# A change to a kernel

A Trainium2 kernel in raw Bass for eight cores. Each change is traced through the code before it is run; then its result is given, and at the end why.

## The inputs

From the reference program:

~~~python
kernel_name = 'mk_prb_d1_jaxref_2048_974eb0'
def setup_inputs(seed: int = 0):
    np.random.seed(seed)
    _w = jnp.asarray
    def _L0_attn_setup():
        import jax, jax.numpy as jnp
        import numpy as np
        NUM_HEADS = 16
        WINDOW = 128
        PERSIST = 16
        key = jax.random.key(seed)
        ks = jax.random.split(key, 6)
        B, S, D, L = (2, 2048, 2048, 512)
        sd = 1.0 / np.sqrt(D)
        sl = 1.0 / np.sqrt(L)
        return {'x': jax.random.normal(ks[0], (B, S, D), dtype=jnp.float32), 'Wq': jax.random.normal(ks[1], (D, D), dtype=jnp.float32) * sd, 'Wkv': jax.random.normal(ks[2], (D, L), dtype=jnp.float32) * sd, 'Wk': jax.random.normal(ks[3], (L, D), dtype=jnp.float32) * sl, 'Wv': jax.random.normal(ks[4], (L, D), dtype=jnp.float32) * sl, 'Wo': jax.random.normal(ks[5], (D, D), dtype=jnp.float32) * sd}
    _L0_attn_in = _L0_attn_setup()
    def _L0_ffn_setup():
        import jax, jax.numpy as jnp
        import numpy as np
        B, S, D, DFF = (4, 4096, 2048, 8192)
        CAPACITY_FACTOR = 0.5
        K = int(CAPACITY_FACTOR * S)
        key = jax.random.key(seed)
        ks = jax.random.split(key, 5)
        hidden_states = jax.random.normal(ks[0], (B, S, D), dtype=jnp.float32)
        router_weight = jax.random.normal(ks[1], (D,), dtype=jnp.float32) * 0.02
        router_bias = jnp.zeros((1,), dtype=jnp.float32)
        w1 = jax.random.normal(ks[2], (D, DFF), dtype=jnp.float32) * (1.0 / np.sqrt(D))
        b1 = jnp.zeros((DFF,), dtype=jnp.float32)
        w2 = jax.random.normal(ks[3], (DFF, D), dtype=jnp.float32) * (1.0 / np.sqrt(DFF))
        b2 = jnp.zeros((D,), dtype=jnp.float32)
        return {'hidden_states': hidden_states, 'router_weight': router_weight, 'router_bias': router_bias, 'w1': w1, 'b1': b1, 'w2': w2, 'b2': b2}
    _L0_ffn_in = _L0_ffn_setup()
    _d = {
        "L0_attn_x": _L0_attn_in["x"],
        "L0_attn_Wq": _L0_attn_in["Wq"],
        "L0_attn_Wkv": _L0_attn_in["Wkv"],
        "L0_attn_Wk": _L0_attn_in["Wk"],
        "L0_attn_Wv": _L0_attn_in["Wv"],
        "L0_attn_Wo": _L0_attn_in["Wo"],
        "L0_ffn_router_weight": _L0_ffn_in["router_weight"],
        "L0_ffn_router_bias": _L0_ffn_in["router_bias"],
        "L0_ffn_w1": _L0_ffn_in["w1"],
        "L0_ffn_b1": _L0_ffn_in["b1"],
        "L0_ffn_w2": _L0_ffn_in["w2"],
        "L0_ffn_b2": _L0_ffn_in["b2"],
    }
    _x0 = _d["L0_attn_x"]
    _d["L0_attn_x"] = jax.random.normal(jax.random.fold_in(jax.random.key(seed), 1), (16, 2048, 2048), dtype=_x0.dtype)
    del _x0
    return _d
~~~

## The kernel

This version passes the check below. Parts that the changes do not touch are left out, as marked.

~~~python
import numpy as np
import ml_dtypes
import concourse.bass as bass
import concourse.mybir as mybir
from concourse.bass_utils import run_bass_kernel_spmd
F32 = mybir.dt.float32
BF16 = mybir.dt.bfloat16
F16 = mybir.dt.float16
AF = mybir.ActivationFunctionType
ALU = mybir.AluOpType
AX = mybir.AxisListType
BF = ml_dtypes.bfloat16
NCORES = 8
BPC = 2
S = 2048
Dm = 2048
DFF = 8192
L = 512
H = 16
HD = 128
PER = 16
BLK = 512
NB = BPC * S // BLK
BPB = S // BLK
NS = BLK // 128
NIT = NS * H
N_IT = NB * NIT
FB = 1024
NFB = BPC * S // FB
FS = FB // 128
NT = BPC * S // 128
SCALE = float(1.0 / np.sqrt(HD))
BIG = 1.0e30
EPS = 1e-5
RT = 8
RS = 12
KS = 6
RB = 6
G_Q, G_KV, G_H = 0, 8, 10
N_GRP = 42
# ... lines 41 to 43 left out
WS_ID = {5: 0, 2: 1, 6: 2, 7: 3, 1: 4}
# ... lines 45 to 47 left out
NG = 4 * NFB
T_WK, T_WV, T_WO = 0, 4, 8
N_TILES = 24
def _build_masks():
    m = np.full((3, 128, 272), BIG, dtype=np.float32)
    r = np.arange(128)[:, None]
    j = np.arange(256)[None, :]
    m[0, :, :256][(j >= 128) & (j <= 128 + r)] = 0.0
    m[1, :, :256][(j <= 15) | ((j >= r + 1) & (j <= r + 128))] = 0.0
    m[2, :, :256][(j >= r + 1) & (j <= r + 128)] = 0.0
    m[2, :, 256:] = 0.0
    return m.astype(BF)
# ... lines 60 to 71 left out
        self.begin, self.end = [], []
# ... lines 73 to 100 left out
    def x_buffer(self, t):
        if t < FS:
            return t
        return (8, 9, 7, 4, 5, 6, 8, 9)[t - FS] if t < 2 * FS else 7
    def x_uses(self, t):
        return [i for i in range(t + 1) if self.x_buffer(i) == self.x_buffer(t)]
    def stored(self, v):
        return sum(self.casts[i] for i in range(v % 2, v + 1, 2))
    def q_stored(self, m):
        return max(p for p, (v, n, tb) in enumerate(self.pos) if tb == m // 2 and n < G_H)
class Second:
    def __init__(self):
        self.units = []
        self.index = {}
        self.ring = []
        self.ring_end = []
        self.ring_period = []
        self.first_tile = {}
        self.parts = {}
# ... lines 120 to 126 left out
        self.base += [(NB - 1, sl, pr) for pr in range(2) for sl in range(4)]
    def tiles(self, p, ids):
        n = len(self.ring)
        self.ring += ids
        self.ring_end += [None] * len(ids)
        self.ring_period += [p] * len(ids)
        return n
    def unit(self, key, engine, n):
        g = len(self.units)
        self.units.append(key)
        self.index[key] = g
        self.first_tile[g] = n
        self.n_evac[engine] += 1
        self.evac.append((engine, self.n_evac[engine]))
        return g
    def period(self, p):
        todo = []
        def out(m, subs):
            for sl in range(4):
                n = self.tiles(p, [T_WO + sl * 4 + r for r in range(4)])
                for s in subs:
                    g = self.unit(("wo", m, sl, s), "V", n)
                    todo.append((g, 0, 2))
                    todo.append((g, 1, 2))
                self.ring_end[n:n + 4] = [len(self.units)] * 4
        if 1 <= p < NB:
            out(p - 1, range(NS))
        if p + 1 < NB:
            for t in range(4):
                n = self.tiles(p, [T_WK + t])
                for j in range(4):
                    todo.append((self.unit(("k", p + 1, t * 4 + j), "A", n), 0, 1))
                self.ring_end[n] = len(self.units)
            for t in range(4):
                n = self.tiles(p, [T_WV + t])
                for s in range(NS):
                    todo.append((self.unit(("v", p + 1, t, s), "V", n), 0, 1))
                self.ring_end[n] = len(self.units)
        if p == NB - 1:
            out(p, (0, 1))
        if p == NB:
            out(p - 1, (2, 3))
        cost = {"wo": 8, "k": 4, "v": 4}
        if 0 <= p < NB:
            total = sum(cost[self.units[g][0]] for g, _, _ in todo)
            self.nslots[p] = NIT
            done = 0
            for part in todo:
                key = self.units[part[0]]
                c = cost[key[0]]
                first = 2 * H + 5 if key[:2] == ("wo", p) else 0
                begin = 2 * H if p == 0 else 0
                l = begin + int((done + c / 2) * (NIT - begin) / total)
                l = max(first, min(NIT - 1, l))
                self.parts.setdefault((p, l), []).append(part)
                done += c
        else:
            first = 0 if p < 0 else 4
            l = first - 1
            for part in todo:
                if part[1] == 0:
                    l += 1
                self.parts.setdefault((p, l), []).append(part)
            self.nslots[p] = l + 2
    def finished(self, slot):
        return [g for g, part, of in self.parts.get(slot, []) if part == of - 1]
def build():
    nc = bass.Bass("TRN2", target_bir_lowering=False)
    F = First()
    P = Second()
    U = P.index
    x_d = nc.dram_tensor("x", [BPC, S, Dm], F32, kind="ExternalInput").ap()
    wq_d = nc.dram_tensor("wq", [Dm, Dm], F32, kind="ExternalInput").ap()
    wkv_d = nc.dram_tensor("wkv", [Dm, L], F32, kind="ExternalInput").ap()
    wk_d = nc.dram_tensor("wk", [L, Dm], F32, kind="ExternalInput").ap()
    wv_d = nc.dram_tensor("wv", [L, Dm], F32, kind="ExternalInput").ap()
    wo_d = nc.dram_tensor("wo", [Dm, Dm], F32, kind="ExternalInput").ap()
    rw_d = nc.dram_tensor("rw", [Dm], F32, kind="ExternalInput").ap()
    rb_d = nc.dram_tensor("rb", [1], F32, kind="ExternalInput").ap()
    w1_d = nc.dram_tensor("w1", [Dm, DFF], F32, kind="ExternalInput").ap()
    b1_d = nc.dram_tensor("b1", [DFF], F32, kind="ExternalInput").ap()
    w2_d = nc.dram_tensor("w2", [DFF, Dm], F32, kind="ExternalInput").ap()
    b2_d = nc.dram_tensor("b2", [Dm], F32, kind="ExternalInput").ap()
    y_d = nc.dram_tensor("y", [BPC, S, Dm], F32, kind="ExternalOutput").ap()
    wt_d = nc.dram_tensor("wt", [N_TILES, 128, 4, 512], BF16).ap()
    w2s_d = nc.dram_tensor("w2s", [4, 7, 2, 2, 128, 4, 512], BF16).ap()
    xnT_d = nc.dram_tensor("xnT_d", [4, 128, 2, 4, 8, 128], F16).ap()
    h_d = nc.dram_tensor("h_d", [NFB, 32, 128, 2048], BF16).ap()
    q_d = nc.dram_tensor("q_d", [NFB, 128, H, 2, BLK], BF16).ap()
    kvl_d = nc.dram_tensor("kvl_d", [NFB, 128, 4, 2, BLK], BF16).ap()
    wr_d = nc.dram_tensor("wr_d", [N_GRP, 128, 2, 8, 256], BF16).ap()
    part_d = nc.dram_tensor("part_d", [NFB, 4, 128, FS, 512], F32).ap()
# ... lines 219 to 222 left out
    def att_source(t):
        if t < T_WV:
            w, r, c = wk_d, 0, t - T_WK
        elif t < T_WO:
            w, r, c = wv_d, 0, t - T_WV
        else:
            w, r, c = wo_d, (t - T_WO) % 4, (t - T_WO) // 4
        return w[r * 512:(r + 1) * 512,
                 c * 512:(c + 1) * 512].rearrange("(c p) n -> p c n", p=128)
    def group_source(n, half):
        if n < G_KV:
            w, c = wq_d, n
        elif n < G_H:
            w, c = wkv_d, n - G_KV
        else:
            w, c = w1_d, n - G_H
        return w[half * 1024:(half + 1) * 1024,
                 c * 256:(c + 1) * 256].rearrange("(c p) n -> p c n", p=128)
    _BASE = 16512
    def A(name, shape, dtype, offset):
        return nc.alloc_sbuf_tensor_at(name, shape, dtype, offset=_BASE + offset)
# ... lines 244 to 298 left out
    p_sb = [A("p_sb%d" % j, [128, 384], BF16, o_s + 768 * j) for j in range(4)]
    pT_sb = [A("pT_sb%d" % j, [128, 384], BF16, o_s + 3072 + 768 * j) for j in range(2)]
    kper = [A("kper%d" % j, [128, H, PER], BF16, o_s + 4608 + 512 * j) for j in range(2)]
    negmax = [A("negmax%d" % j, [128, 1], F32, o_s + 5632 + 32 * j) for j in range(4)]
    rsum = [A("rsum%d" % j, [128, 1], F32, o_s + 5760 + 32 * j) for j in range(4)]
    rinv = [A("rinv%d" % j, [128, 1], F32, o_s + 5888 + 32 * j) for j in range(4)]
    acc = A("acc", [128, 4, FS, 512], F32, o_z)
    hS = [A("hS%d" % j, [128, 8, 512], BF16, o_z + 65536 + 8192 * j) for j in range(2)]
    ring2 = [A("ring2_%d" % j, [128, 4, 512], BF16, o_z + 81920 + 4096 * j) for j in range(RS)]
    hT = [A("hT0", [128, 8, 2, 2, 512], BF16, o_z + 169984),
          A("hT1", [128, 8, 2, 2, 512], BF16, o_z + 131072)]
    base2 = [A("base2_%d" % j, [128, 2, 256], F32, o_s + 2048 * j) for j in range(3)]
    ps_f = [nc.alloc_psum_tensor("ps%d" % j, [128, 512], F32) for j in range(8)]
    ps_d, ps_s, ps_p, ps_o = ps_f[0:4], ps_f[4:6], ps_f[6], ps_f[7]
    def as_bf(ps):
        return ps[:].bitcast(BF16)
    def as_h(ps):
        return ps[:].bitcast(F16)
    def sem(name):
        return nc.alloc_semaphore(name)
    d_id, d_b1, d_mask, d_small = sem("d_id"), sem("d_b1"), sem("d_mask"), sem("d_small")
    v_set, g_zero, t_set, a_set = sem("v_set"), sem("g_zero"), sem("t_set"), sem("a_set")
    l_x = [sem("l_x%d" % j) for j in range(10)]
# ... lines 322 to 335 left out
    l_kvl = [sem("l_kvl%d" % j) for j in range(2)]
# ... lines 337 to 341 left out
    t_pT, a_pT, t_av, a_av = sem("t_pT"), sem("a_pT"), sem("t_av"), sem("a_av")
# ... lines 343 to 348 left out
    def x_rows(t):
        return x_d[t * 128 // S, t * 128 % S:t * 128 % S + 128, :]
    NPOS = len(F.pos)
    NV = len(F.visits)
    def f1_done(p, m):
        return 7 * p + F1_AT[m]
    A5, A2, A12, A21, A22, A11 = range(1, 7)
    V12, VY, V21, VU, V22, V11 = range(1, 7)
    def f1_event(p, i):
        return 6 * p + i
    def f1_bank(p, m):
        return ps_f[(F.slot[p] + F1_BANK[m]) % 8]
    def tr_bank(t, hf):
        return ps_f[(F.tr_slot[t] + hf) % 8]
# ... lines 363 to 376 left out
    def wait_bank_left(e, b):
        n = len(F.owner)
        wait_slot_free(e, max(i for i in range(n - 8, n) if i % 8 == b))
    def wait_results_stored(e, p):
        for j in range(2):
            e.wait_ge(st_h[j], 16 * len(range(j, p + 1, 2)))
    def wait_rows_loaded(e, t):
        e.wait_ge(l_x[F.x_buffer(t)], 16 * len(F.x_uses(t)))
    def wait_all_base_stored(e):
        for j in range(RB):
            e.wait_ge(st_part[j], 16 * len(range(j, len(P.base), RB)))
    evac_sem = {"V": v_d, "A": a_d}
    def wait_unit_evicted(e, g):
        engine, n = P.evac[g]
        e.wait_ge(evac_sem[engine], n)
    def wait_evicted(e, key):
        wait_unit_evicted(e, U[key])
    def wait_tile(e, n):
        e.wait_ge(l_ring[n % RT], 16 * (n // RT + 1))
    def f2_done(G, st, k):
        return 56 * G + 8 * st + k + 1
    def f2_added(G, st, k):
        uses = [F2_USES[m] for m in F2_ORDER]
        return 80 * G + 8 * sum(uses[:st]) + uses[st] * (k + 1)
    def f2_tile(G, st, D, ch):
        return 28 * G + 4 * st + 2 * D + ch
    S_AT = {7: 1, 1: 2, 6: 3, 2: 4, 5: 5}
    S_BUF = {7: 0, 1: 1, 6: 0, 2: 1, 5: 0}
    T_AT = {6: 1, 3: 2, 1: 3, 4: 4, 7: 5}
    WS_AT = {5: 1, 2: 1, 1: 2, 6: 3, 7: 3}
    B_ADD = [((1, 0), (1, 4), (1, 2)), ((0, 1), (1, 3), (1, 5)),
             ((0, 0), (2, 1), (2, 5)), ((1, 1), (2, 2), (3, 3))]
    def base_n(m, sl, s):
        return P.base.index((m, sl, s // 2))
    def slot_k(n):
        return n % KS
    def window(it):
        t = it // NIT % BPB * NS + it % NIT // H
        return t >= 1, t >= 2
    def columns(it):
        back, first = window(it)
        return slice(0 if back else 128, 272 if first else 256)
    def tensor_program(e):
        def setup():
            e.wait_ge(d_id, 48)
            e.wait_ge(d_small, 48)
            e.wait_ge(v_set, 1)
            e.transpose(as_bf(ps_f[0])[:, 0:16], stg_bf[:], id_bf[0:16, 0:16]).then_inc(t_set, 1)
            e.wait_ge(d_b1, 16)
            e.transpose(ps_f[1][:, 0:64], stg_f32[:], id_f32[0:64, 0:64]).then_inc(t_set, 1)
            e.matmul(ps_f[2][:, 0:1], ones_row[:], rb_sb[:], start=True,
                     stop=True).then_inc(t_set, 1)
        def transposes(t):
            e.wait_ge(a_xn, t + 1)
            src = xn0[t % 3] if t < FS else xn
            for hf in range(2):
                a = F.tr_slot[t] + hf
                if a >= 8:
                    wait_slot_free(e, a - 8)
                for c in range(8):
                    i = e.transpose(as_h(tr_bank(t, hf))[:, c * 128:(c + 1) * 128],
                                    src[:, 8 * hf + c, :], id_h[:])
                i.then_inc(t_tr, 1)
        def gate(t):
            e.wait_ge(v_tr, t + 1)
            e.wait_ge(a_tr, t + 1)
            if t == 0:
                e.wait_ge(a_set, 1)
            for c in range(16):
                src = (xr[t // FS][:, t % FS // 4, c // 8, t % 4, c % 8, :] if t < 2 * FS
                       else xnt[:, c // 8, c % 8, :])
                i = e.matmul(tr_bank(t, 0)[:, 0:1], src, rwT[:, c:c + 1],
                             start=(c == 0), stop=(c == 15))
            i.then_inc(t_gate, 1)
# ... lines 451 to 491 left out
        def ffn2(G, st):
# ... lines 493 to 496 left out
            for k in range(8):
                D, s = k // 4, k % 4
                if st > 0:
                    e.wait_ge(v_f2, f2_added(G, st - 1, k))
                elif G > 0:
                    e.wait_ge(v_f2, f2_added(G - 1, 6, k))
                elif k < 4:
                    wait_unit_evicted(e, len(P.units) - 4 + (k - len(P.units)) % 4)
                elif k < 6:
                    e.wait_ge(a_exp, N_IT)
                elif k == 6:
                    e.wait_ge(a_pT, N_IT)
                else:
                    e.wait_ge(a_av, N_IT)
                if k == 0 and st == 0:
                    e.wait_ge(l_hT[G % 2], 16 * (G // 2 + 1))
                if k == 0 and m in S_AT:
                    e.wait_ge(v_S, 5 * G + S_AT[m])
                out = ps_f[k][:].rearrange("p (h n) -> p h n", h=2)
                bias = G % 4 == 0 and m in (4, 3)
                if bias:
# ... lines 518 to 520 left out
                for c in range(8):
                    tile = f2_tile(G, st, D, c // 4)
                    if s == 0 and c % 4 == 0:
                        e.wait_ge(l_ring2[tile % RS], 16 * (tile // RS + 1))
                    i = e.matmul(ps_f[k][:], a[:, c, s * 128:(s + 1) * 128],
                                 ring2[tile % RS][:, c % 4, :],
                                 start=(c == 0 and m not in (6, 7) and not bias), stop=(c == 7),
                                 skip_group_check=m in (6, 7))
                i.then_inc(t_f2, 1)
        def dense(g, part, parts):
            key = P.units[g]
            kind, m = key[0], key[1]
            ps, n = ps_d[g % 4], P.first_tile[g]
            if part == 0:
                if g >= 4:
                    wait_unit_evicted(e, g - 4)
                else:
                    wait_bank_left(e, g)
            if kind == "k":
                j = key[2] % 4
                if j == 0:
                    wait_tile(e, n)
                if key[2] == 0:
                    e.wait_ge(l_kvl[m % 2], 16 * (m // 2 + 1))
                for c in range(4):
                    i = e.matmul(ps[:], ring[n % RT][:, c, j * 128:(j + 1) * 128],
                                 kvlatT[m % 2][:, c, :], start=(c == 0), stop=(c == 3))
            elif kind == "v":
                s = key[3]
                if s == 0:
                    wait_tile(e, n)
                for c in range(4):
                    i = e.matmul(ps[:], kvlatT[m % 2][:, c, s * 128:(s + 1) * 128],
                                 ring[n % RT][:, c, :], start=(c == 0), stop=(c == 3))
            else:
                sl, s = key[2], key[3]
                if sl == 0 and part == 0:
                    e.wait_ge(a_av, m * NIT + (s + 1) * H)
                for c in range(part * 8, part * 8 + 8):
                    if s % 2 == 0 and c % 4 == 0:
                        wait_tile(e, n + c // 4)
                    i = e.matmul(ps[:], qT[m % 2][:, c, s * 128:(s + 1) * 128],
                                 ring[(n + c // 4) % RT][:, c % 4, :],
                                 start=(c == 0), stop=(c == 15))
            if part == parts - 1:
                i.then_inc(t_d, 1)
        def scores(it):
            m, s, h = it // NIT, it % NIT // H, it % H
            b2 = it % 2
            if it % NIT == 0:
                e.wait_ge(l_q[m % 2], 16 * (m // 2 + 1))
                wait_evicted(e, ("k", m, 15))
            if it % (NIT * BPB) == 0:
                e.wait_ge(v_per, 2 * (m // BPB) + 1)
            if it >= 2:
                e.wait_ge(a_exp, it - 1)
            else:
                wait_bank_left(e, 4 + b2)
            back, first = window(it)
            q = qT[m % 2][:, h, s * 128:(s + 1) * 128]
            a, b = slot_k(m * NS + s + KS - 1), slot_k(m * NS + s)
            ps = ps_s[b2]
            if back and a < b:
                i = e.matmul(ps[:, 0:256].rearrange("p (s n) -> p s n", n=128), q,
                             kbuf[:, a:b + 1, h, :], start=True, stop=True)
            else:
                if back:
                    e.matmul(ps[:, 0:128], q, kbuf[:, a, h, :], start=True, stop=True)
                i = e.matmul(ps[:, 128:256], q, kbuf[:, b, h, :], start=True, stop=True)
            if first:
                i = e.matmul(ps[:, 256:272], q, kper[m // BPB][:, h, :],
                             start=True, stop=True)
            i.then_inc(t_sc, 1)
        def transpose_p(it):
            b4 = it % 4
            e.wait_ge(v_p, it + 1)
            if it >= 1:
                e.wait_ge(a_pT, it)
            else:
                wait_bank_left(e, 6)
            back, first = window(it)
            pT = as_bf(ps_p)
            for c in [0] * back + [1] + [2] * first:
                i = e.transpose(pT[:, c * 128:(c + 1) * 128],
                                p_sb[b4][:, c * 128:(c + 1) * 128], id_bf[:])
            i.then_inc(t_pT, 1)
        def attend(it):
            m, s, h = it // NIT, it % NIT // H, it % H
            if it % NIT == 0:
                wait_evicted(e, ("v", m, 3, NS - 1))
            if it % (NIT * BPB) == 0:
                e.wait_ge(v_per, 2 * (m // BPB) + 2)
            e.wait_ge(a_pT, it + 1)
            if it >= 1:
                e.wait_ge(a_av, it)
            else:
                wait_bank_left(e, 7)
            back, first = window(it)
            p = pT_sb[it % 2]
            hs = slice(h * 128, (h + 1) * 128)
            keys = [vbuf[:, slot_k(m * NS + s + KS - 1), hs], vbuf[:, slot_k(m * NS + s), hs],
                    vper[m // BPB][:, hs]]
            seen = [0] * back + [1] + [2] * first
            for c in seen:
                i = e.matmul(ps_o[:, 0:128], keys[c], p[:, c * 128:(c + 1) * 128],
                             start=(c == seen[0]), stop=(c == seen[-1]))
            i.then_inc(t_av, 1)
        setup()
        for t in range(FS):
            transposes(t)
            if t >= 1:
                gate(t - 1)
        gate(FS - 1)
        for p in range(NPOS):
            ffn1(p)
        for p, l in P.slots:
            it = p * NIT + l
            if 0 <= it < N_IT and p >= 0:
                scores(it)
            for g, part, parts in P.parts.get((p, l), []):
                dense(g, part, parts)
            if 0 <= it - 2 < N_IT and p >= 0:
                transpose_p(it - 2)
            if 0 <= it - 3 < N_IT and p >= 0:
                attend(it - 3)
        for G in range(NG):
            for st in range(7):
                ffn2(G, st)
    def vector_program(e):
# ... lines 650 to 652 left out
        def norm_stats(t):
            wait_rows_loaded(e, t)
            src = xs[F.x_buffer(t)]
            for k in range(4):
                e.bn_stats(bnst[t % 2][:, k * 6:(k + 1) * 6],
                           src[:, k * 512:(k + 1) * 512]).then_inc(v_bn, 1)
            e.wait_ge(v_bn, 4 * (t + 1))
            e.bn_aggr(mvar[t % 2][:], bnst[t % 2][:]).then_inc(v_mv, 1)
            e.wait_ge(v_mv, t + 1)
            e.tensor_scalar(vareps[:, t:t + 1], mvar[t % 2][:, 1:2], EPS, None,
                            ALU.add).then_inc(v_var, 1)
        def norm_coef(t):
            e.wait_ge(g_rstd, t + 1)
            e.scalar_tensor_tensor(s1c[:, t:t + 1], mvar[t % 2][:, 0:1], -1.0,
                                   rstd[:, t:t + 1], ALU.mult, ALU.mult).then_inc(v_s, 1)
            e.tensor_scalar(s0c[:, t:t + 1], rstd[:, t:t + 1], 1.0, None,
                            ALU.add).then_inc(v_s, 1)
        def evict_tr(t):
            if t < 2 * FS:
                e.wait_ge(t_tr, 2 * t + 1)
                dst = xr[t // FS][:, t % FS // 4, 0, t % 4, :, :]
            else:
                e.wait_ge(t_tr, 2 * t + 2)
                dst = xnt[:, 0, :, :]
            e.tensor_copy(dst, as_h(tr_bank(t, 0)).rearrange("p (c n) -> p c n", n=128)
                          ).then_inc(v_tr, 1)
        def weight_sum(v, i):
            x, out = wraw[v % 2], wsum[v % 2]
            if i == 0:
                e.wait_ge(l_w[v % 2], 32 * (v // 2 + 1))
                if v >= 2:
                    e.wait_ge(t_f1, f1_done(F.end[v - 2], 7))
                e.tensor_tensor(out[:, 0:2].rearrange("q i c n -> q c i n"),
                                x[:, 0].rearrange("q c (i n) -> q c i n", i=2),
# ... lines 687 to 798 left out
        e.tensor_scalar(gcol[:], tgate[:], 0.5, 0.5, ALU.mult, ALU.add).then_inc(v_gate, 1)
        e.tensor_scalar(ngcol[:], tgate[:], -0.5, -0.5, ALU.mult, ALU.add).then_inc(v_gate, 1)
        def evict(g):
            key = P.units[g]
            kind, m = key[0], key[1]
            ps = ps_d[g % 4]
            e.wait_ge(t_d, g + 1)
            if kind == "v":
                t, s = key[2], key[3]
                if m > 0 and s == 0:
                    e.wait_ge(t_av, (m - 1) * NIT + 2 * H + 4 * t + 4)
                i = e.tensor_copy(vbuf[:, slot_k(m * NS + s), t * 512:(t + 1) * 512], ps[:])
            else:
                sl, s = key[2], key[3]
                n = base_n(m, sl, s)
                e.wait_ge(l_base[n % RB], 16 * (n // RB + 1))
                r = m * NS + s
                i = e.scalar_tensor_tensor(base[n % RB][:, s % 2, :], base[n % RB][:, s % 2, :],
                                           s0c[:, r:r + 1], ps[:], ALU.mult, ALU.add)
            i.then_inc(v_d, 1)
        def persist(b):
            sk = slot_k(b * BPB * NS)
            wait_evicted(e, ("k", b * BPB, 15))
            e.tensor_copy(kper[b][:], kbuf[:, sk, :, 0:PER]).then_inc(v_per, 1)
            wait_evicted(e, ("v", b * BPB, 3, NS - 1))
            e.wait_ge(g_zero, 2)
            e.tensor_copy(vper[b][0:PER, :], vbuf[0:PER, sk, :]).then_inc(v_per, 1)
        def mask_max(it):
            m, s = it // NIT, it % NIT // H
            t = (m % BPB) * NS + s
            cols = columns(it)
            ps = ps_s[it % 2]
            e.wait_ge(t_sc, it + 1)
            e.tensor_tensor_reduce(ps[:, cols], ps[:, cols], masks_sb[:, min(t, 2), cols],
                                   1.0, 3.0e38, ALU.add, ALU.min,
                                   negmax[it % 4][:]).then_inc(v_max, 1)
        def invert(it):
            e.wait_ge(a_exp, it + 1)
            e.reciprocal(rinv[it % 4][:], rsum[it % 4][:]).then_inc(v_inv, 1)
        def normalize(it):
            b4 = it % 4
            e.wait_ge(v_inv, it + 1)
            p = p_sb[b4][:, columns(it)]
            e.tensor_scalar(p, p, rinv[b4][:], None, ALU.mult).then_inc(v_p, 1)
        before = []
        for p, l in P.slots:
            it = p * NIT + l
            if it == 0:
                wait_results_stored(e, NPOS - 1)
                for j in range(4):
                    e.memset(p_sb[j][:, 256:384], 0.0).then_inc(v_set, 1)
                e.wait_ge(d_mask, 48)
            for g in before:
                if P.evac[g][0] == "V":
                    evict(g)
            before = P.finished((p, l))
            if p >= 0 and l == 0 and p % BPB == 0 and p < NB:
                persist(p // BPB)
            if p >= 0 and 0 <= it < N_IT:
                mask_max(it)
            if p >= 0 and 0 <= it - 1 < N_IT:
                invert(it - 1)
            if p >= 0 and 0 <= it - 1 < N_IT:
                normalize(it - 1)
        def hidden_sum(G, m):
            h = hT[G % 2]
            a11, a12, a21, a22 = h[:, :, 0, 0], h[:, :, 1, 0], h[:, :, 0, 1], h[:, :, 1, 1]
            out = hS[S_BUF[m]][:]
            if m == 7:
# ... lines 868 to 870 left out
                else:
                    e.wait_ge(t_d, len(P.units))
                i = e.tensor_tensor(out, a12, a22, ALU.subtract)
            elif m == 1:
                if G > 0:
                    e.wait_ge(t_f2, f2_done(G - 1, F2_ORDER.index(2), 7))
# ... lines 877 to 924 left out
    def scalar_program(e):
        for t in range(1, FS, 2):
            e.dma_start(out=xs[t][:], in_=x_rows(t)).then_inc(l_x[t], 16)
        def setup():
            e.wait_ge(t_set, 1)
            e.copy(rwT[:], as_bf(ps_f[0])[:, 0:16]).then_inc(a_set, 1)
            e.wait_ge(t_set, 2)
            e.copy(b1T[:], ps_f[1][:, 0:64]).then_inc(a_set, 1)
            e.wait_ge(t_set, 3)
            e.activation(out=rbh[:], in_=ps_f[2][:, 0:1], func=AF.Copy,
                         scale=0.5).then_inc(a_set, 1)
# ... lines 936 to 948 left out
        def evict_tr(t):
            e.wait_ge(t_tr, 2 * t + 2)
            dst = (xr[t // FS][:, t % FS // 4, 1, t % 4, :, :] if t < 2 * FS
                   else xnt[:, 1, :, :])
            e.copy(dst, as_h(tr_bank(t, 1)).rearrange("p (c n) -> p c n", n=128)
                   ).then_inc(a_tr, 1)
        def evict_gate(t):
            e.wait_ge(t_gate, t + 1)
            e.copy(tgate[:, t:t + 1], tr_bank(t, 0)[:, 0:1]).then_inc(a_gate, 1)
        def copy_product(p, m):
            e.wait_ge(t_f1, f1_done(p, m))
            if p >= 2:
                e.wait_ge(v_f1, f1_event(p - 2, V11))
            dst = m5c[p % 2] if m == 5 else m2c[p % 2]
            e.copy(dst[:], f1_bank(p, m)[:]).then_inc(a_f1, 1)
        def result(p, i, k):
            v, n, tb = F.pos[p]
# ... lines 966 to 1007 left out
        def evict(g):
            key = P.units[g]
            m, j = key[1], key[2]
            ps = ps_d[g % 4]
            e.wait_ge(t_d, g + 1)
            if m > 0:
                e.wait_ge(t_sc, (m - 1) * NIT + 2 * H + j + 1)
            sk = slot_k(m * NS)
            src = ps[:].rearrange("p (s n) -> p s n", n=128)
            if sk + NS <= KS:
                i = e.copy(kbuf[:, sk:sk + NS, j, :], src)
            else:
                e.copy(kbuf[:, sk:KS, j, :], src[:, 0:KS - sk, :])
                i = e.copy(kbuf[:, 0:sk + NS - KS, j, :], src[:, KS - sk:NS, :])
            i.then_inc(a_d, 1)
        def exponent(it):
            b4 = it % 4
            e.wait_ge(v_max, it + 1)
            if it >= 4:
                e.wait_ge(t_pT, it - 3)
            cols = columns(it)
            if it < 4:
                e.wait_ge(v_set, 7)
            e.activation(out=p_sb[b4][:, cols], in_=ps_s[it % 2][:, cols], func=AF.Exp,
                         bias=negmax[b4][:], scale=-1.0,
                         accum_out=rsum[b4][:]).then_inc(a_exp, 1)
        def copy_pT(it):
            e.wait_ge(t_pT, it + 1)
            if it >= 2:
                e.wait_ge(t_av, it - 1)
            back, first = window(it)
            cols = slice(0 if back else 128, 384 if first else 256)
            e.copy(pT_sb[it % 2][:, cols], as_bf(ps_p)[:, cols]).then_inc(a_pT, 1)
        def copy_out(it):
            m, s, h = it // NIT, it % NIT // H, it % H
            e.wait_ge(t_av, it + 1)
            e.copy(qT[m % 2][:, h, s * 128:(s + 1) * 128],
                   ps_o[:, 0:128]).then_inc(a_av, 1)
        before = []
        for p, l in P.slots:
            it = p * NIT + l
            for g in before:
                if P.evac[g][0] == "A":
                    evict(g)
            before = P.finished((p, l))
            if p >= 0 and 0 <= it < N_IT:
                exponent(it)
            if p >= 0 and 0 <= it - 2 < N_IT:
                copy_pT(it - 2)
            if p >= 0 and 0 <= it - 3 < N_IT:
                copy_out(it - 3)
        def load_hidden(G):
            if G == 1:
                e.wait_ge(t_av, N_IT)
                wait_all_base_stored(e)
            else:
                e.wait_ge(t_f2, f2_done(G - 2, 6, 7))
                e.wait_ge(v_S, 5 * (G - 1))
            e.dma_start(out=hT[G % 2][:].rearrange("p n i k t -> p n (i k t)"),
                        in_=h_d[G // 4, 8 * (G % 4):8 * (G % 4) + 8].rearrange("n p t -> p n t")
                        ).then_inc(l_hT[G % 2], 16)
        def store_rows(fb, i, sl):
            e.wait_ge(v_f2, f2_added(4 * fb + 3, 5 if i else 6, sl // 2 * 4 + 3))
            row = fb * FB + i * 512
            e.dma_start(out=y_d[row // S, row % S:row % S + 512, sl * 512:(sl + 1) * 512]
                        .rearrange("(s p) n -> p s n", p=128),
                        in_=acc[:, sl, 4 * i:4 * i + 4, :]).then_inc(st_y[4 * i + sl], 16)
# ... lines 1075 to 1081 left out
    def sync_program(e):
        def load_rows(t):
            b, uses = F.x_buffer(t), F.x_uses(t)
            if len(uses) > 1:
                e.wait_ge(a_xn, uses[-2] + 1)
            elif b == 9:
                e.wait_ge(t_set, 2)
            e.dma_start(out=xs[b][:], in_=x_rows(t)).then_inc(l_x[b], 16)
        def store_weights(v):
            e.wait_ge(l_w[v % 2], 32 * (v // 2 + 1))
            e.dma_start(out=wr_d[F.visits[v][0]], in_=wraw[v % 2][:]).then_inc(st_wr[v % 2], 16)
        def store_transposed(t):
            e.wait_ge(v_tr, t + 1)
            e.wait_ge(a_tr, t + 1)
            hf, s = (t - 2 * FS) // 4, t % 4
            e.dma_start(out=xnT_d[hf][:, :, s].rearrange("p h c n -> p h (c n)"),
                        in_=xnt[:].rearrange("p h c n -> p h (c n)")).then_inc(st_xnT, 16)
        def load_tokens(tb):
            e.wait_ge(t_f1, f1_done(F.final_of[tb - 2], 7))
            e.wait_ge(st_xnT, 16 * 2 * FS)
            for hf in range(2):
                e.dma_start(out=xr[tb % 2][:, hf], in_=xnT_d[2 * (tb - 2) + hf]
                            ).then_inc(l_xr[tb % 2], 16)
        def store_w2(u):
            Q, n = u // 8, u % 8
            e.wait_ge(v_w2, 3 * (u + 1))
            dst = w2s_d[Q, :, :, n // 4, :, n % 4, :]
            e.dma_start(out=dst[0:5].rearrange("m d p n -> p m d n"),
                        in_=w2sum[:].rearrange("p m (d h) n -> p m d (h n)", d=2)
                        ).then_inc(st_w2, 16)
            for k in range(2):
                for D in range(2):
                    e.dma_start(out=dst[5 + k, D].rearrange("p (h n) -> p h n", h=2),
                                in_=w2raw[:, k, 2 * D:2 * D + 2, k, :]).then_inc(st_w2, 16)
        def store_result(p):
            v, n, tb = F.pos[p]
            e.wait_ge(a_f1, f1_event(p, A11))
            if n >= G_H:
                dst = h_d[tb, n - G_H]
            elif n >= G_KV:
                j = 2 * (n - G_KV)
                dst = kvl_d[tb, :, j:j + 2].rearrange("p i k t -> p (i k t)")
            else:
                dst = q_d[tb, :, 2 * n:2 * n + 2].rearrange("p i k t -> p (i k t)")
            e.dma_start(out=dst, in_=hst[p % 2][:].rearrange("p i k t -> p (i k t)")
                        ).then_inc(st_h[p % 2], 16)
# ... lines 1128 to 1154 left out
        def load_queries(m):
            if m >= 2:
                e.wait_ge(t_d, U["wo", m - 2, 3, NS - 1] + 1)
            e.dma_start(out=qT[m % 2][:], in_=q_d[m // 2, :, :, m % 2, :]).then_inc(l_q[m % 2], 16)
        def load_latent(m):
            if m >= 2:
                e.wait_ge(t_d, U["v", m - 2, 3, NS - 1] + 1)
            e.dma_start(out=kvlatT[m % 2][:], in_=kvl_d[m // 2, :, :, m % 2, :]).then_inc(l_kvl[m % 2], 16)
        def load_tile(n):
            if n >= RT:
                e.wait_ge(t_d, P.ring_end[n - RT])
            e.dma_start(out=ring[n % RT][:], in_=wt_d[P.ring[n]]).then_inc(l_ring[n % RT], 16)
        def load_operand(n):
            G, i = n // 28, n % 28
            if n >= RS:
                G0, i0 = (n - RS) // 28, (n - RS) % 28
                e.wait_ge(t_f2, f2_done(G0, i0 // 4, i0 // 2 % 2 * 4 + 3))
            st, D, ch = i // 4, i // 2 % 2, i % 2
            e.dma_start(out=ring2[n % RS][:],
                        in_=w2s_d[G % 4, W2_ID[F2_ORDER[st]], D, ch]
                        ).then_inc(l_ring2[n % RS], 16)
        e.wait_ge(t_f1, f1_done(F.final_of[2], 7))
        wait_results_stored(e, F.q_stored(NB - 1))
        e.wait_ge(c_att, 16 * N_TILES)
        load_latent(0)
# ... lines 1180 to 1186 left out
        for n in range(RT, len(P.ring)):
# ... lines 1188 to 1199 left out
            load_tile(n)
        e.wait_ge(t_av, N_IT)
        for n in range(28 * NG):
            load_operand(n)
        for j in range(8):
            e.wait_ge(st_y[j], 16 * NFB)
    def gpsimd_program(e):
# ... lines 1207 to 1211 left out
        def inverse_std(t):
            e.wait_ge(v_var, t + 1)
            e.tensor_tensor(rstd[:, t:t + 1], vareps[:, t:t + 1], mhalf[:],
                            ALU.pow).then_inc(g_rstd, 1)
        def load_group(v):
            n = F.visits[v][0]
            if v >= 2:
                e.wait_ge(v_ws, 3 * (v - 1))
                e.wait_ge(t_f1, f1_done(F.end[v - 2], 4))
                e.wait_ge(st_wr[v % 2], 16 * F.stored(v - 2))
            for half in range(2):
                src = group_source(n, half) if F.casts[v] else wr_d[n][:, half]
                e.dma_start(out=wraw[v % 2][:, half], in_=src).then_inc(l_w[v % 2], 16)
        def load_w2(u):
            if u == 0:
                e.wait_ge(a_xn, 2 * FS)
            else:
                e.wait_ge(v_w2, 3 * u)
                e.wait_ge(st_w2, 80 * u)
            e.dma_start(out=w2raw[:].rearrange("p i l j n -> p i (l j n)"),
                        in_=w2_d[256 * u:256 * (u + 1), :].rearrange("(i p) n -> p i n", p=128)
                        ).then_inc(l_w2, 16)
# ... lines 1234 to 1256 left out
        def load_base(n):
            m, sl, pr = P.base[n]
            if n >= RB:
                e.wait_ge(st_part[n % RB], 16 * (n // RB))
            r = (m % BPB) * BLK + pr * 256
            e.dma_start(out=base[n % RB][:],
                        in_=x_d[m // BPB, r:r + 256, sl * 512:(sl + 1) * 512]
                        .rearrange("(s p) n -> p s n", p=128)).then_inc(l_base[n % RB], 16)
        def store_part(n):
            m, sl, pr = P.base[n]
            s = m % 2 * NS + pr * 2
            wait_evicted(e, ("wo", m, sl, pr * 2 + 1))
            e.dma_start(out=part_d[m // 2, sl][:, s:s + 2, :],
                        in_=base[n % RB][:]).then_inc(st_part[n % RB], 16)
# ... lines 1271 to 1276 left out
        def load_base2(n):
            fb, b, k = n // 32, n // 8 % 4, n % 8
            (i, j), _, _ = B_ADD[b]
            if n >= 3:
                e.wait_ge(g_base, n - 2)
            else:
                e.wait_ge(a_pT, N_IT)
                e.wait_ge(t_av, N_IT)
            D, u = k // 4, i * 4 + k % 4
            e.dma_start(out=base2[n % 3][:],
                        in_=part_d[fb, 2 * D:2 * D + 2, :, u, j * 256:(j + 1) * 256]
                        .rearrange("l p n -> p l n")).then_inc(l_base2[n % 3], 16)
        def add_base2(n):
            fb, b, k = n // 32, n // 8 % 4, n % 8
            (i, j), (Q, m), _ = B_ADD[b]
            D, u = k // 4, i * 4 + k % 4
            e.wait_ge(l_base2[n % 3], 16 * (n // 3 + 1))
            e.wait_ge(v_f2, f2_added(4 * fb + Q, F2_ORDER.index(m), k))
            out = acc[:, 2 * D:2 * D + 2, u, j * 256:(j + 1) * 256]
            e.tensor_tensor(out, out, base2[n % 3][:], ALU.add).then_inc(g_base, 1)
# ... lines 1297 to 1305 left out
        def _(e):
            tensor_program(e)
        @block.vector
        def _(e):
            vector_program(e)
        @block.scalar
        def _(e):
            scalar_program(e)
        @block.sync
        def _(e):
            sync_program(e)
        @block.gpsimd
        def _(e):
            gpsimd_program(e)
    mybir.codegen_inst_isa_subclasses(nc)
    return nc
_NC_CACHE = {}
# ... lines 1323 to 1368 left out
~~~

## The check

Each version is built for the chip and then run in the instruction-level simulator with its race detector on. The run must end, and the outputs must be finite and agree with the reference within bounds. A version can fail by a data race, a semaphore race, a deadlock, NaN or inf, wrong values, a read of memory that it has not written, or a refusal by the build. The simulator fills memory that was never written with NaN and refuses most reads of bytes that still belong to an earlier tile. The race detector takes semaphore waits and drains, with what follows from them, as order. Queue order serves between TensorE's matmuls and transposes, except in the row-tile case below; on another engine it does not order a compute instruction's write after an earlier compute instruction's read, whatever the distance. It also counts as data races, when nothing orders them, two engines on one PSUM bank and 32-partition quadrant, reads included; two matmuls from different row tiles of one tiling mode into one bank and quadrant; and two Pool instructions in which different Q7 cores both read or both write the same 16 partitions, the cores being counted from each operand's start partition. A wait on an engine's compute instruction covers its earlier compute instructions. Most reads of SBUF or PSUM bytes last written under another tensor's name are refused, padding included.

## Change 1, to the kernel above

~~~diff
--- before.py
+++ after.py
@@ -151,35 +151,58 @@
                 self.ring_end[n:n + 4] = [len(self.units)] * 4
         if 1 <= p < NB:
             out(p - 1, range(NS))
-        if p + 1 < NB:
+        def keys(m, t):
+            n = self.tiles(p, [T_WK + t])
+            for j in range(4):
+                todo.append((self.unit(("k", m, t * 4 + j), "A", n), 0, 1))
+            self.ring_end[n] = len(self.units)
+        def values(m, t, subs):
+            n = self.tiles(p, [T_WV + t])
+            for s in subs:
+                todo.append((self.unit(("v", m, t, s), "V", n), 0, 1))
+            self.ring_end[n] = len(self.units)
+        spans = []
+        if p == -1:
+            keys(0, 0)
+            values(0, 0, range(NS))
+        elif p == 0:
+            for t in range(1, 4):
+                keys(0, t)
+                values(0, t, range(NS))
+            spans.append((len(todo), 0, 12))
             for t in range(4):
-                n = self.tiles(p, [T_WK + t])
-                for j in range(4):
-                    todo.append((self.unit(("k", p + 1, t * 4 + j), "A", n), 0, 1))
-                self.ring_end[n] = len(self.units)
+                values(1, t, (0, 1))
+            spans.append((len(todo), 12, 2 * H))
             for t in range(4):
-                n = self.tiles(p, [T_WV + t])
-                for s in range(NS):
-                    todo.append((self.unit(("v", p + 1, t, s), "V", n), 0, 1))
-                self.ring_end[n] = len(self.units)
+                keys(1, t)
+            for t in range(4):
+                values(1, t, (2, 3))
+            spans.append((len(todo), 2 * H, NIT))
+        elif p + 1 < NB:
+            for t in range(4):
+                keys(p + 1, t)
+            for t in range(4):
+                values(p + 1, t, range(NS))
         if p == NB - 1:
             out(p, (0, 1))
         if p == NB:
             out(p - 1, (2, 3))
         cost = {"wo": 8, "k": 4, "v": 4}
         if 0 <= p < NB:
-            total = sum(cost[self.units[g][0]] for g, _, _ in todo)
             self.nslots[p] = NIT
-            done = 0
-            for part in todo:
-                key = self.units[part[0]]
-                c = cost[key[0]]
-                first = 2 * H + 5 if key[:2] == ("wo", p) else 0
-                begin = 2 * H if p == 0 else 0
-                l = begin + int((done + c / 2) * (NIT - begin) / total)
-                l = max(first, min(NIT - 1, l))
-                self.parts.setdefault((p, l), []).append(part)
-                done += c
+            i = 0
+            for upto, begin, end in spans or [(len(todo), 0, NIT)]:
+                total = sum(cost[self.units[g][0]] for g, _, _ in todo[i:upto])
+                done = 0
+                for part in todo[i:upto]:
+                    key = self.units[part[0]]
+                    c = cost[key[0]]
+                    first = 2 * H + 5 if key[:2] == ("wo", p) else 0
+                    l = begin + int((done + c / 2) * (end - begin) / total)
+                    l = max(first, min(NIT - 1, l))
+                    self.parts.setdefault((p, l), []).append(part)
+                    done += c
+                i = upto
         else:
             first = 0 if p < 0 else 4
             l = first - 1
@@ -413,6 +436,10 @@
     def window(it):
         t = it // NIT % BPB * NS + it % NIT // H
         return t >= 1, t >= 2
+    def pT_half(it):
+        return as_bf(ps_p)[:, it % 2 * 512:it % 2 * 512 + 384]
+    def out_half(it):
+        return ps_o[:, it % 2 * 128:it % 2 * 128 + 128]
     def columns(it):
         back, first = window(it)
         return slice(0 if back else 128, 272 if first else 256)
@@ -547,8 +574,10 @@
                                  kvlatT[m % 2][:, c, :], start=(c == 0), stop=(c == 3))
             elif kind == "v":
                 s = key[3]
-                if s == 0:
+                if s % 2 == 0:
                     wait_tile(e, n)
+                if key[2] == 0 and s == 0:
+                    e.wait_ge(l_kvl[m % 2], 16 * (m // 2 + 1))
                 for c in range(4):
                     i = e.matmul(ps[:], kvlatT[m % 2][:, c, s * 128:(s + 1) * 128],
                                  ring[n % RT][:, c, :], start=(c == 0), stop=(c == 3))
@@ -569,8 +598,11 @@
             b2 = it % 2
             if it % NIT == 0:
                 e.wait_ge(l_q[m % 2], 16 * (m // 2 + 1))
+            if it < H:
+                wait_evicted(e, ("k", 0, h))
+            elif it % NIT == 0:
                 wait_evicted(e, ("k", m, 15))
-            if it % (NIT * BPB) == 0:
+            if it % (NIT * BPB) == 2 * H:
                 e.wait_ge(v_per, 2 * (m // BPB) + 1)
             if it >= 2:
                 e.wait_ge(a_exp, it - 1)
@@ -594,25 +626,27 @@
         def transpose_p(it):
             b4 = it % 4
             e.wait_ge(v_p, it + 1)
-            if it >= 1:
-                e.wait_ge(a_pT, it)
+            if it >= 2:
+                e.wait_ge(a_pT, it - 1)
             else:
                 wait_bank_left(e, 6)
             back, first = window(it)
-            pT = as_bf(ps_p)
+            pT = pT_half(it)
             for c in [0] * back + [1] + [2] * first:
                 i = e.transpose(pT[:, c * 128:(c + 1) * 128],
                                 p_sb[b4][:, c * 128:(c + 1) * 128], id_bf[:])
             i.then_inc(t_pT, 1)
         def attend(it):
             m, s, h = it // NIT, it % NIT // H, it % H
-            if it % NIT == 0:
+            if it < H:
+                wait_evicted(e, ("v", 0, h // 4, NS - 1))
+            elif it % NIT == 0:
                 wait_evicted(e, ("v", m, 3, NS - 1))
-            if it % (NIT * BPB) == 0:
+            if it % (NIT * BPB) == 2 * H:
                 e.wait_ge(v_per, 2 * (m // BPB) + 2)
             e.wait_ge(a_pT, it + 1)
-            if it >= 1:
-                e.wait_ge(a_av, it)
+            if it >= 2:
+                e.wait_ge(a_av, it - 1)
             else:
                 wait_bank_left(e, 7)
             back, first = window(it)
@@ -622,7 +656,7 @@
                     vper[m // BPB][:, hs]]
             seen = [0] * back + [1] + [2] * first
             for c in seen:
-                i = e.matmul(ps_o[:, 0:128], keys[c], p[:, c * 128:(c + 1) * 128],
+                i = e.matmul(out_half(it), keys[c], p[:, c * 128:(c + 1) * 128],
                              start=(c == seen[0]), stop=(c == seen[-1]))
             i.then_inc(t_av, 1)
         setup()
@@ -805,7 +839,7 @@
             e.wait_ge(t_d, g + 1)
             if kind == "v":
                 t, s = key[2], key[3]
-                if m > 0 and s == 0:
+                if m > 0 and s == (2 if m == 1 else 0):
                     e.wait_ge(t_av, (m - 1) * NIT + 2 * H + 4 * t + 4)
                 i = e.tensor_copy(vbuf[:, slot_k(m * NS + s), t * 512:(t + 1) * 512], ps[:])
             else:
@@ -852,7 +886,7 @@
                 if P.evac[g][0] == "V":
                     evict(g)
             before = P.finished((p, l))
-            if p >= 0 and l == 0 and p % BPB == 0 and p < NB:
+            if p >= 0 and l == H + 4 and p % BPB == 0 and p < NB:
                 persist(p // BPB)
             if p >= 0 and 0 <= it < N_IT:
                 mask_max(it)
@@ -1037,12 +1071,12 @@
                 e.wait_ge(t_av, it - 1)
             back, first = window(it)
             cols = slice(0 if back else 128, 384 if first else 256)
-            e.copy(pT_sb[it % 2][:, cols], as_bf(ps_p)[:, cols]).then_inc(a_pT, 1)
+            e.copy(pT_sb[it % 2][:, cols], pT_half(it)[:, cols]).then_inc(a_pT, 1)
         def copy_out(it):
             m, s, h = it // NIT, it % NIT // H, it % H
             e.wait_ge(t_av, it + 1)
             e.copy(qT[m % 2][:, h, s * 128:(s + 1) * 128],
-                   ps_o[:, 0:128]).then_inc(a_av, 1)
+                   out_half(it)).then_inc(a_av, 1)
         before = []
         for p, l in P.slots:
             it = p * NIT + l
~~~

### Trace

1. Hunks in order.
 - `Second.period`: `keys`/`values` helpers. Period -1 makes 8 units; period 0 gets three spans; tile order and `ring_end` follow.
 - New `pT_half(it)` (bank `ps_p`, bf16 column 0 or 512) and `out_half(it)` (bank `ps_o`, fp32 column 0 or 128).
 - `dense`, kind v: `wait_tile` at even s, plus an `l_kvl` wait at t=0, s=0.
 - `scores`: per-head `a_d` wait for it<16; `v_per` wait moved to it%256 == 32.
 - `transpose_p`: `a_pT` wait goes from it to it-1; output in a half.
 - `attend`: per-tile `v_d` wait for it<16; `v_per` wait moved; `a_av` wait goes from it to it-1; output in a half.
 - Vector `evict`: `t_av` wait at s=2 for m=1. `persist` moves to l=20.
 - Scalar `copy_pT`, `copy_out`: read the halves.

2. Period 0, span one. 24 units of cost 4 give total 96 and l = int((done+2)*12/96), so two units per slot: keys(0,1) in slots 0,0,1,1; values(0,1) in 2,2,3,3; keys(0,2) in 4,4,5,5; values in 6,6,7,7; keys(0,3) in 8,8,9,9; values in 10,10,11,11. Can `wait_evicted(e, ("k", 0, h))` precede its own product? scores(4) needs the slot 0 unit, evicted by ACT in slot 1. scores(8) needs slot 4, scores(12) needs slot 8. attend(4), in slot 7, needs a unit of slot 3; attend(12), in slot 15, one of slot 11. Each lies earlier in every queue, so no cycle here.

3. Span two: 8 value units over slots 12 to 31, subs 0 and 1 of m=1. Their vbuf slots are (4+s)%6 = 4 and 5. Block 0 uses 0 to 3, so skipping the `t_av` wait overwrites nothing live. The `l_kvl[1]` wait comes with the first of them, (1,0,0). The place of `load_latent(1)` among the sync loads is in left-out lines and is not judged.

4. Span three: 24 units over slots 32 to 63, l = 32+int((done+2)/3). Unit k(1,0) is at 32 and k(1,15) at 52. ACT evict of k(1,j) waits `t_sc` >= 33+j: j=0 evicts in slot 33 after scores(32), j=15 in slot 53 needs 48. Value (1,0,2) sits at l=54, evicts in slot 55 and needs `t_av` >= 36; attend(35) was in slot 38. All are reachable. Subs 2 and 3 write vbuf slots 0 and 1, and the s=2 wait stands before both, with 4t+4 covering heads of tile t.

5. Does `persist` still read intact data at l=20? For b=0 it copies `kbuf[:, 0]` after `wait_evicted ("k",0,15)`, produced in slot 9. The first overwriter is k(1,0), behind `t_sc` >= 33, and scores(32) waits `v_per` >= 1, so the read is ordered first. The vbuf overwriter waits `t_av` >= 36, and attend(32) waits `v_per` >= 2. For b=1, slot_k(16)=4 is overwritten by m=5 (slots 2,3,4,5); those evictions carry `t_sc` >= 289 and the matching `t_av`, behind scores(288) and attend(288), which wait `v_per` 3 and 4. The first use of kper and vper is at t=2, exactly it%256 == 32. This one closes.

6. Operands of the halves. Half 1 of `ps_p` spans bf16 columns 512 to 895 of 1024, inside the 2 KiB bank; half 1 of `ps_o` spans fp32 128 to 255. `copy_pT` reads only blocks that the transposes wrote. `attend` of one half may clear has_written bits of the other, but that group is already stopped, and the Trainium skill's PSUM page says only bits are cleared, not data. Values stay right.

7. Ordering on bank 6. TensorE slot order: scores(n), dense, transpose_p(n-2), attend(n-3). ACT slot order: evictions, exponent(n), copy_pT(n-2), copy_out(n-3). Can transpose_p(it) run beside copy_pT(it-1)? The writer waits `v_p` >= it+1 and `a_pT` >= it-1. The latter covers copy_pT(it-2) only.
 Through `v_p`: normalize(it) follows invert(it), which follows `a_exp` >= it+1, i.e. exponent(it). ACT instructions before exponent(it) reach copy_pT(it-3). copy_pT(it-1) stands in ACT slot it+1, after exponent(it+1).

8. Other TensorE waits before transpose_p(it), in slot it+2: scores(it+2) waits `a_exp` >= it+1, again exponent(it). The preceding attend(it-2) waits `a_pT` >= it-1, copy_pT(it-2). Could a dense wait add the edge? Take it=1, slot 3: the two dense units there wait for units g-4 made in slot 1, evicted at the start of slot 2. Those are value or key evictions that precede copy_pT(0) in ACT slot 2. The unit pair of slot 1 is keys, so the `a_d` wait covers ACT work only up to the start of slot 2. scores(3) waits for k(0,3) of period -1. `wait_bank_left(e, 6)` concerns an owner from the first part of the program; its body is left out, but it is a wait on earlier owners, not on `a_pT`.

9. The reverse direction: does copy_pT(0) wait past transpose_p(1)? It waits `t_pT` >= 1, which transpose_p(0) meets. Nothing there awaits the second transpose. So ACT may read columns 128 to 255 of half 0 while TensorE writes half 1 of the same bank, all 128 partitions. For a middle trip, it=100: the wait is `a_pT` >= 99, which is copy_pT(98), and copy_pT(99) is free to overlap. The last, it=511, is the same with copy_pT(510).

10. The addresses are disjoint, yet does that save it? The Trainium skill's PSUM page states that a TensorE write and a ScalarE read on one bank and quadrant collide whatever the columns, and that guards must be by bank and quadrant. The check counts this as a data race. The old wait `a_pT` >= it gave exactly the missing edge.

11. Bank 7 likewise. attend(it) waits `a_pT` >= it+1, i.e. copy_pT(it), in ACT slot it+2, and `a_av` >= it-1, i.e. copy_out(it-2). copy_out(it-1) comes just after copy_pT(it) in that ACT slot, so it is uncovered: at it=1 the matmul into columns 128 to 255 and copy_out(0) reading columns 0 to 127 are unordered. A second conflict of the same kind.

12. Remaining places. The handover to `ffn2` still waits `a_pT` and `a_av` >= N_IT, which cover all copies. `scores` keeps two separate banks. Even-s `wait_tile` repeats a met threshold for full value tiles and is harmless. For key and value tiles `ring_end` is the unit count after each tile, set before any later tile, so ring reuse stays ordered.

13. Weighing: the schedule rearrangement, the moved persist and the seeds close without a cycle or a stale read in the printed lines. The double use of banks 6 and 7 leaves a TensorE write and a ScalarE read unordered from it=1 on. The forecast is a PSUM bank conflict reported as a data race early in attention period 0; a stall from the hidden sync order is only a remote alternative.

Verdict before the run: it fails with a data race (chance of passing: 4 in 100).

### Result

The version failed with a data race.

~~~text
PsumBankConflict: PSUM bank conflict (core 0): Activation READ(ps6) and the earlier PE WRITE(ps6) both use PSUM bank 6, partitions 0-31, and nothing orders them: the earlier instruction is PE instruction #10505 and engine Activation is only synchronized with PE instructions through #10495.
Prior Instruction I-12786 :  PE Matmult out=[dt.bfloat16@ps6_set+640:[[1024, 128], [1, 128]]] in=[dt.bfloat16@id_bf_sb_43_set:[[128, 128], [1, 128]], dt.bfloat16@p_sb1_127_set+128:[[384, 128], [1, 128]]] start_tensor_calc=True stop_tensor_calc=True is_transpose=True tile_size=(128, 128) tile_position=(0, 0)  update:S[t_pT]++1
Current Instruction I-45545 : ACT TensorCopy out=[dt.bfloat16@pT_sb0_130_set+128:[[384, 128], [1, 128]]] in=[dt.bfloat16@ps6_set+128:[[1024, 128], [1, 128]]]  update:S[a_pT]++1
~~~

## Trying a fix

Steps 7 to 10 found it: PE #10505 is transpose_p(1), writing ps6+640 from p_sb1; Activation's copy_pT(0), reading ps6+128, covers PE only through #10495. Step 11 names the bank 7 twin. Each TensorE write must wait for the previous copy; all eight banks are taken.

~~~diff
--- before.py
+++ after.py
@@ -627,6 +627,6 @@
             b4 = it % 4
             e.wait_ge(v_p, it + 1)
-            if it >= 2:
-                e.wait_ge(a_pT, it - 1)
+            if it >= 1:
+                e.wait_ge(a_pT, it)
             else:
                 wait_bank_left(e, 6)
@@ -646,6 +646,6 @@
                 e.wait_ge(v_per, 2 * (m // BPB) + 2)
             e.wait_ge(a_pT, it + 1)
-            if it >= 2:
-                e.wait_ge(a_av, it - 1)
+            if it >= 1:
+                e.wait_ge(a_av, it)
             else:
                 wait_bank_left(e, 7)
~~~

The two waits put copy_pT(it-1) before transpose_p(it) and copy_out(it-1) before attend(it), so one engine at a time holds bank 6 or 7. Both copies stand one slot earlier than their waiter, as in the passing version, so no cycle arises. The halves, spans and moved persist stay. The remaining risk is the left-out sync order: load_latent(1) may come too late for the new value units, which would be a deadlock hidden so far. Chance of passing: 82 in 100.

The patched version passed the check.

The pass confirms that the two waits close the reported conflict, and no deadlock shows; the patched version was not run on a chip. It cures the fault but gives up the overlap the halves allowed. The bank 7 wait was never tested alone. "Each TensorE write must wait for the previous copy" holds only while both trips share a bank: one trip's two products take 1,280 bytes, so trips could alternate between banks 6 and 7, with `transpose_p(it)` waiting for `copy_out(it-2)`.

## Why change 1 failed

The deciding rule is in the check's text and the Trainium skill's PSUM page: two engines on one bank and quadrant have to be ordered, whatever the columns. Before the change, `a_pT` >= it and `a_av` >= it held each TensorE write into banks 6 and 7 until the previous trip's copy was done.

A chip would be harmed when the two overlap: the same page measured wrong colliding reads and status 1004. Not run here.

The trace in hindsight. Steps 7 to 10 decide it, and their conclusion holds: `v_p` reaches only `exponent(it)`, and `a_pT` >= it-1 only `copy_pT(it-2)`. The result confirms bank 6. The bank 7 conflict of step 11 is real by the code but was not reported; the patched version orders both banks. The doubt about the sync load order that step 3 left to unprinted lines is answered by the run: the patched version keeps the failing version's spans and loads, adds only order, and passed. Step 8 is wrong that the body of `wait_bank_left` is left out: it is printed, and what is left out is the body of `wait_slot_free`, which it calls. The message bears out the step's conclusion for the first trips.

To carry over. When a PSUM buffer is split into two halves of one bank and a wait is loosened by one trip, check that the other engine's read of the previous half is still ordered before the new write, because the guard goes by bank and quadrant, not by columns.
